# A change to a kernel

A Trainium2 kernel in Tile for eight cores. Each change is traced through the code before it is run; then its result is given, and at the end why.

## The inputs

From the reference program:

~~~python
kernel_name = 'mk_seq_postln_d1_jaxref_r4_49c945'
_drawn_inputs = setup_float32
def setup_float32(seed: int=0):
    np.random.seed(seed)
    _w = jnp.asarray
    def _L0_attn_setup():
        import jax, jax.numpy as jnp
        import numpy as np
        DIM_MODEL = 512
        DQK = 64
        DV = 64
        NUM_HEADS = 32
        NUM_GROUPS = 8
        H_PER_G = NUM_HEADS // NUM_GROUPS
        ROPE_THETA = 10000.0
        RMS_EPS = 1e-06
        def _rope(x):
            d = x.shape[-1]
            s = x.shape[-2]
            inv_freq = 1.0 / ROPE_THETA ** (jnp.arange(0, d, 2, dtype=jnp.float32) / d)
            ang = jnp.arange(s, dtype=jnp.float32)[:, None] * inv_freq[None, :]
            cos, sin = (jnp.cos(ang), jnp.sin(ang))
            x1, x2 = (x[..., :d // 2], x[..., d // 2:])
            return jnp.concatenate([x1 * cos - x2 * sin, x2 * cos + x1 * sin], axis=-1)
        key = jax.random.key(0)
        k1, k2, k3 = jax.random.split(key, 3)
        b, s = (2, 512)
        concat = NUM_HEADS * DQK + NUM_GROUPS * (DQK + DV)
        x = jax.random.normal(k1, (b, s, DIM_MODEL), dtype=jnp.float32)
        w_in = jax.random.normal(k2, (concat, DIM_MODEL), dtype=jnp.float32) * DIM_MODEL ** (-0.5)
        w_out = jax.random.normal(k3, (DIM_MODEL, NUM_HEADS * DV), dtype=jnp.float32) * (NUM_HEADS * DV) ** (-0.5)
        rms_w = jnp.ones((DIM_MODEL,), dtype=jnp.float32)
        return {'x': x, 'w_in': w_in, 'w_out': w_out, 'rms_w': rms_w}
    _L0_attn_in = _L0_attn_setup()
    def _L0_ffn_setup():
        import jax, jax.numpy as jnp
        import numpy as np
        def ternary_quantize(t, threshold, scale):
            return jnp.where(t > threshold, scale, jnp.where(t < -threshold, -scale, 0.0)).astype(t.dtype)
        key = jax.random.key(0)
        k1, k2, k3 = jax.random.split(key, 3)
        B, S, D = (4, 1024, 512)
        x = jax.random.normal(k1, (B, S, D), dtype=jnp.float32)
        weight = jax.random.normal(k2, (D, D), dtype=jnp.float32) * 0.02
        rram_variation = jax.random.normal(k3, (D, D), dtype=jnp.float32) * 0.05
        return {'x': x, 'weight': weight, 'rram_variation': rram_variation}
    _L0_ffn_in = _L0_ffn_setup()
    _d = {'L0_attn_x': _L0_attn_in['x'], 'L0_attn_w_in': _L0_attn_in['w_in'], 'L0_attn_w_out': _L0_attn_in['w_out'], 'L0_attn_rms_w': _L0_attn_in['rms_w'], 'L0_ffn_weight': _L0_ffn_in['weight'], 'L0_ffn_rram_variation': _L0_ffn_in['rram_variation']}
    _x0 = _d['L0_attn_x']
    _d['L0_attn_x'] = jax.random.normal(jax.random.fold_in(jax.random.key(0), 1), (2, 1024, 512), dtype=_x0.dtype)
    del _x0
    return _d
def setup_float32(seed=0):
    import zlib
    import numpy as np
    out = dict(_drawn_inputs(seed))
    spreads = {'L0_attn_rms_w': (1.0, 0.2)}
    factors = {}
    for name, (base, spread) in spreads.items():
        noise = np.random.default_rng([zlib.crc32(name.encode()), seed]).standard_normal(out[name].shape)
        drawn = base * np.exp(spread * noise) if base else spread * noise
        out[name] = jnp.asarray(drawn.astype(out[name].dtype))
    for name, factor in factors.items():
        out[name] = (out[name] * factor).astype(out[name].dtype)
    return out
def setup_inputs():
    return {k: jnp.asarray(v).astype(jnp.bfloat16) for k, v in setup_float32(0).items()}
~~~

## The kernel

This version passes the check below.

~~~python
import numpy as np
import ml_dtypes
from concourse import mybir, bass
from concourse.libnrt import (PhysicalAddress, get_dma_mask_from_physical, logical_to_physical_core_id)
ET = mybir.EngineType
SAFE = 1e18
AF = mybir.ActivationFunctionType
OP = mybir.AluOpType
BF = mybir.dt.bfloat16
F32 = mybir.dt.float32
bf16 = ml_dtypes.bfloat16
def input_shard_spec():
    return {
        "L0_attn_x": ("core_a", None, None),
        "L0_attn_w_out": (None, ("core_b", "hbm")),
    }
def _peer(arm, r):
    lg = arm.logical - arm.logical % 8 + r
    ph = logical_to_physical_core_id(lg, arm.node_id_4, trn_type="TRN2")
    pa = PhysicalAddress.from_phys(ph, node_id=arm.node_id_4)
    return pa, get_dma_mask_from_physical(int(arm) % 128, ph)
def _pick(mask, lo, n):
    e = [k for k in range(16) if mask >> k & 1]
    return sum(1 << k for k in e[lo:lo + n])
def _tables():
    d, s = 64, 1024
    inv = 1.0 / 10000.0 ** (np.arange(0, d, 2, dtype=np.float32) / d)
    ang = np.arange(s, dtype=np.float32)[:, None] * inv[None, :].astype(np.float32)
    cos, sin = np.cos(ang).T, np.sin(ang).T
    c = np.concatenate([cos] * 4, 0)
    sn = np.concatenate([-sin, sin, -sin, sin], 0)
    ident = np.eye(128, dtype=np.float32)
    rot = np.zeros((128, 128), np.float32)
    for m in range(128):
        rot[m ^ 32, m] = 1.0
    half = (np.arange(128)[:, None] // 64 == np.arange(128)[None, :] // 64).astype(np.float32)
    pair = 0.25 * (np.arange(128)[:, None] % 32 == np.arange(128)[None, :] % 32)
    return c.astype(bf16), sn.astype(bf16), np.concatenate([ident, rot, 2 * ident, half], 1).astype(bf16), pair.astype(np.float32)
def kernel(tc, ins, outs):
    nc = tc.nc
    x, w_in, w_out = ins["L0_attn_x"], ins["L0_attn_w_in"], ins["L0_attn_w_out"]
    rms_w, fw, fv = ins["L0_attn_rms_w"], ins["L0_ffn_weight"], ins["L0_ffn_rram_variation"]
    out = outs[0]
    tcos, tsin, tmat, tpair = _tables()
    dcos = nc.inline_tensor(tcos, name="tcos")
    dsin = nc.inline_tensor(tsin, name="tsin")
    dmat = nc.inline_tensor(tmat, name="tmat")
    dpair = nc.inline_tensor(tpair, name="tpair")
    def mm(o, l, r, start, stop):
        nc.tensor.matmul(o, lhsT=l, rhs=r, start=start, stop=stop, skip_group_check=True)
    with (
        tc.tile_pool(name="const", bufs=1) as cp,
        tc.tile_pool(name="work", bufs=2) as wp,
        tc.tile_pool(name="psS", bufs=2, space=bass.MemoryType.PSUM) as psS,
        tc.tile_pool(name="psO", bufs=2, space=bass.MemoryType.PSUM) as psO,
        tc.tile_pool(name="psM", bufs=2, space=bass.MemoryType.PSUM) as psM,
        tc.manual_schedule(engines={ET.PE, ET.Activation, ET.SP, ET.Pool, ET.DVE}),
    ):
        xT = cp.tile([128, 4, 1024], BF, name="xT")
        wraw = cp.tile([128, 4, 768], BF, name="wraw")
        rw = cp.tile([128, 4], BF, name="rw")
        mats = cp.tile([128, 512], BF, name="mats")
        ident, rotm, ident2, half = (mats[:, i * 128:(i + 1) * 128] for i in range(4))
        cosT = cp.tile([128, 1024], BF, name="cosT")
        sinT = cp.tile([128, 1024], BF, name="sinT")
        x0 = cp.tile([128, 2, 512], BF, name="x0")
        nc.scalar.dma_start(out=mats[:], in_=dmat[:, :])
        nc.scalar.dma_start(out=x0[:], in_=x[0, 0:256, :].rearrange("(j p) m -> p j m", p=128))
        sq4 = nc.sync.partition_id() % 4
        nc.sync.dma_start_transpose(out=wraw[:, :, 512:640], in_=w_in[bass.ds(sq4 * 128 + 2048, 128), :])
        nc.sync.dma_start_transpose(out=wraw[:, :, 0:512], in_=w_in[bass.ds(sq4 * 512, 512), :])
        nc.sync.dma_start_transpose(out=wraw[:, :, 640:768], in_=w_in[bass.ds(sq4 * 128 + 2560, 128), :])
        nc.scalar.dma_start(out=rw[:], in_=rms_w[:].rearrange("(k p) -> p k", p=128))
        nc.scalar.dma_start(out=cosT[:, 0:256], in_=dcos[:, 0:256])
        nc.scalar.dma_start(out=sinT[:, 0:256], in_=dsin[:, 0:256])
        nc.scalar.preload_act_table_set("natural_log_exp_and_others")
        for b in range(1, 4):
            nc.sync.dma_start_transpose(out=xT[:, :, b * 256:(b + 1) * 256], in_=x[0, b * 256:(b + 1) * 256, :])
        nc.sync.dma_start(out=cosT[:, 256:1024], in_=dcos[:, 256:1024])
        nc.sync.dma_start(out=sinT[:, 256:1024], in_=dsin[:, 256:1024])
        woT = cp.tile([128, 4, 512], BF, name="woT")
        fT = cp.tile([128, 4, 512], BF, name="fT")
        vT = cp.tile([128, 4, 512], BF, name="vT")
        nc.sync.dma_start_transpose(out=woT[:], in_=w_out[:, :])
        nc.sync.dma_start_transpose(out=fT[:], in_=fw[:, :])
        nc.sync.dma_start_transpose(out=vT[:], in_=fv[:, :])
        pair = cp.tile([128, 128], F32, name="pair")
        xres = [cp.tile([128, 128 if e == 2 else 512], BF, name=f"xres{e}") for e in range(3)]
        def load_res():
            nc.sync.dma_start(out=pair[:], in_=dpair[:, :])
            nc.sync.dma_start(out=xres[0][:], in_=x[0, bass.ds(sq4 * 128, 128), :])
            for t in range(3):
                nc.sync.dma_start(out=xres[1][32 * t:32 * t + 32, :], in_=x[0, bass.ds(sq4 * 32 + 512 + 128 * t, 32), :])
            for o in range(4):
                nc.sync.dma_start(out=xres[2][32 * o:32 * o + 32, :],
                                  in_=x[0, bass.ds(sq4 * 32 + 896, 32), o * 128:(o + 1) * 128])
        eps6 = cp.tile([128, 1], F32, name="eps6")
        nc.vector.memset(eps6[:], 1e-6)
        eps5 = cp.tile([128, 1], F32, name="eps5")
        nc.vector.memset(eps5[:], 1e-5)
        ln33 = cp.tile([128, 1], F32, name="ln33")
        nc.vector.memset(ln33[:], float(np.log(0.33)))
        ones = cp.tile([128, 128], BF, name="ones")
        nc.vector.memset(ones[:], 1.0)
        zeros = cp.tile([128, 512], BF, name="zeros")
        nc.vector.memset(zeros[:], 0.0)
        v1 = cp.tile([128, 8, 2, 65], BF, name="v1")
        nc.vector.memset(v1[:, :, :, 64:65], 1.0)
        rcv = [cp.tile([128, 4, 128 if e == 2 else 512], BF, name=f"rcv{e}") for e in range(3)]
        g = [cp.tile([128, (8, 6, 2)[e], 512], BF, name=f"g{e}") for e in range(3)]
        wT = cp.tile([128, 6, 4, 128], BF, name="wT")
        qk = cp.tile([128, 5, 1024], BF, name="qk")
        ob = cp.tile([128, 8, 512], BF, name="ob")
        oT = cp.tile([128, 4, 1024], BF, name="oT")
        wfT = cp.tile([128, 4, 512], BF, name="wfT")
        rb, cs, s4s, qss, qrs = {}, {}, {}, {}, {}
        def clear(e):
            nc.gpsimd.memset(g[e][:], 0.0)
        def scale_w(f):
            if f in (0, 5):
                o, i = wT[:, f], wraw[:, :, 512 + 128 * (f // 5):640 + 128 * (f // 5)]
                (nc.gpsimd if f == 5 else nc.vector).tensor_tensor(
                    out=o, in0=i, in1=rw[:].unsqueeze(2).to_broadcast([128, 4, 128]), op=OP.mult)
            else:
                (nc.gpsimd if f == 4 else nc.vector).tensor_tensor(out=wT[:, f].rearrange("p k (g d) -> p k g d", g=2),
                                        in0=wraw[:, :, 0:512].rearrange("p k (g h d) -> p h k g d", g=2, h=4)[:, f - 1],
                                        in1=rw[:].unsqueeze(2).unsqueeze(3).to_broadcast([128, 4, 2, 64]), op=OP.mult)
        def prep0(b):
            bs = slice(b * 256, (b + 1) * 256)
            sq = wp.tile([128, 4, 256], BF, name="sq")
            if b == 0:
                pt = psM.tile([128, 4, 256], BF, name="ptx", tag="M")
                for j in range(2):
                    for k in range(4):
                        nc.tensor.transpose(pt[:, k, j * 128:(j + 1) * 128], x0[:, j, k * 128:(k + 1) * 128], ident)
                nc.vector.tensor_copy(out=xT[:, :, bs], in_=pt[:])
                nc.scalar.activation(out=sq[:], in_=pt[:], func=AF.Square)
                s4s[b] = sq
                return
            nc.scalar.activation(out=sq[:], in_=xT[:, :, bs], func=AF.Square)
            s2 = wp.tile([128, 2, 256], BF, name="s2")
            nc.vector.tensor_tensor(out=s2[:], in0=sq[:, 0:2, :], in1=sq[:, 2:4, :], op=OP.add)
            s4 = wp.tile([128, 1, 256], BF, name="s4")
            nc.vector.tensor_tensor(out=s4[:], in0=s2[:, 0:1, :], in1=s2[:, 1:2, :], op=OP.add)
            s4s[b] = s4
        def prep1(b):
            bs = slice(b * 256, (b + 1) * 256)
            s4 = s4s.pop(b)
            nk = s4.shape[1]
            ps = psM.tile([128, 258], F32, name="pss", tag="M")
            for k in range(nk):
                mm(ps[:, 0:256], ones[:], s4[:, k, :], k == 0, k == nk - 1)
            for j in range(2):
                for k in range(nk):
                    mm(ps[:, 256 + j:257 + j], s4[:, k, j * 128:(j + 1) * 128], ones[:, 0:1], k == 0, k == nk - 1)
            lr = wp.tile([128, 258], F32, name="lr")
            nc.scalar.activation(out=lr[:], in_=ps[:], func=AF.Ln, scale=1.0 / 512, bias=eps6[:])
            r = cp.tile([128, 258], F32, name=f"rb{b}")
            nc.scalar.activation(out=r[:], in_=lr[:], func=AF.Exp, scale=-0.5)
            c = cp.tile([128, 2, 256], BF, name=f"cs{b}")
            eng = nc.gpsimd if b else nc.vector
            eng.tensor_tensor(out=c[:, 0, :], in0=cosT[:, bs], in1=r[:, 0:256], op=OP.mult)
            eng.tensor_tensor(out=c[:, 1, :], in0=sinT[:, bs], in1=r[:, 0:256], op=OP.mult)
            rb[b], cs[b] = r, c
        early = {}
        def proj(b, f0, n, part=None):
            bs = slice(b * 256, (b + 1) * 256)
            ps = early.pop(b, None)
            done = int(ps is not None)
            if not done:
                ps = psM.tile([128, 512], F32, name="ps", tag="M")
            for j in range(done, part or n):
                for k in range(4):
                    mm(ps[:, j * 256:(j + 1) * 256], wT[:, f0 + j, k, :], xT[:, k, bs], k == 0, k == 3)
            if part:
                early[b] = ps
                return
            if n == 1:
                for j in range(2):
                    for k in range(4):
                        mm(ps[:, 256 + j * 128:384 + j * 128], xT[:, k, b * 256 + j * 128:b * 256 + (j + 1) * 128],
                           wT[:, 5, k, :], k == 0, k == 3)
            if b not in qss:
                qss[b] = wp.tile([128, 5, 256], BF, name="qs")
            nc.scalar.copy(out=qss[b][:, f0:f0 + n, :], in_=ps[:, 0:n * 256].rearrange("p (j t) -> p j t", j=n))
            if n == 1:
                for j in range(2):
                    nc.vector.tensor_scalar(out=v1[:, 2 * b + j, :, 0:64],
                                            in0=ps[:, 256 + j * 128:384 + j * 128].rearrange("p (g d) -> p g d", g=2),
                                            scalar1=rb[b][:, 256 + j:257 + j], scalar2=None, op0=OP.mult)
        def rotate(b):
            qrs[b] = wp.tile([128, 5, 256], BF, name="qr")
            for i in range(4):
                nc.sync.dma_start(out=qrs[b][32 * i:32 * i + 32], in_=qss[b][32 * (i ^ 1):32 * (i ^ 1) + 32])
        def rope(b, f0, n):
            bs = slice(b * 256, (b + 1) * 256)
            qs = qss[b][:, f0:f0 + n, :]
            if b in qrs:
                pr = qrs[b][:, f0:f0 + n, :]
            else:
                pt = psM.tile([128, 512], F32, name="pr", tag="M")
                mm(pt[:, 0:n * 256], rotm, qs.rearrange("p j t -> p (j t)"), True, True)
                pr = pt[:, 0:n * 256].rearrange("p (j t) -> p j t", j=n)
            c = cs[b]
            cb = c[:, 0, :].unsqueeze(1).to_broadcast([128, n, 256])
            sb = c[:, 1, :].unsqueeze(1).to_broadcast([128, n, 256])
            t1 = wp.tile([128, 5, 256], BF, name="t1")
            nc.vector.tensor_tensor(out=t1[:, 0:n], in0=qs, in1=cb, op=OP.mult)
            t2 = wp.tile([128, 5, 256], BF, name="t2")
            nc.vector.tensor_tensor(out=t2[:, 0:n], in0=pr, in1=sb, op=OP.mult)
            nc.vector.tensor_tensor(out=qk[:, f0:f0 + n, bs], in0=t1[:, 0:n], in1=t2[:, 0:n], op=OP.add)
        fu = {}
        def ffn_weights(i):
            a, step = divmod(i, 5)
            f, o = fT[:, a, :], wfT[:, a, :]
            if step == 0:
                fu[a] = [wp.tile([128, 512], BF, name=n) for n in ("ft", "fu")]
            t, u = fu[a]
            if step == 0:
                nc.vector.tensor_scalar(out=t[:], in0=f, scalar1=0.2, scalar2=None, op0=OP.is_gt)
            elif step == 1:
                nc.vector.tensor_scalar(out=u[:], in0=f, scalar1=-0.2, scalar2=None, op0=OP.is_lt)
            elif step == 2:
                nc.vector.tensor_tensor(out=u[:], in0=u[:], in1=t[:], op=OP.subtract)
            elif step == 3:
                nc.vector.tensor_scalar(out=t[:], in0=vT[:, a, :], scalar1=-1 / 0.6, scalar2=None, op0=OP.mult)
            else:
                nc.vector.tensor_tensor(out=o, in0=u[:], in1=t[:], op=OP.add)
        chunks = ((0, 2), (2, 2), (4, 2), (6, 1), (7, 1))
        its = []
        for c, (b0, nb) in enumerate(chunks):
            for h in range(4):
                if nb == 2:
                    its += [(c, h, (b0, b0 + 1), i == 0, i == c) for i, b0 in enumerate([2 * c] + list(range(0, 2 * c, 2)))]
                else:
                    n0 = b0 - 4
                    its += [(c, h, (b0,) + tuple(range(n0)), True, False), (c, h, tuple(range(n0, b0)), False, True)]
        P, po = {}, {}
        rls = cp.tile([128, 8, 4, 2], F32, name="rls")
        def qk_it(n):
            c, h, kbs, diag, last = its[n]
            b0, nb = chunks[c]
            s = psS.tile([128, 2, 512], F32, name="s", tag="S")
            m = 0
            for j, kb in enumerate(kbs):
                q0 = 128 if kb == b0 + 1 else 0
                w = nb * 128 - q0
                for gg in range(2):
                    sl = slice(64 * gg, 64 * gg + 64)
                    mm(s[:, gg, m:m + w], qk[sl, 0, kb * 128:(kb + 1) * 128],
                       qk[sl, 1 + h, b0 * 128 + q0:(b0 + nb) * 128], True, True)
                m += w
            p = wp.tile([128, 2, 512], BF, name="p", bufs=5)
            nc.scalar.activation(out=p[:, :, 0:m], in_=s[:, :, 0:m], func=AF.Exp, scale=0.125)
            if diag:
                if nb == 2:
                    pd = p[:].rearrange("p g (s q) -> p g s q", s=2)[:, :, :, 0:128]
                    pat = [[0, 2], [0, 2], [1, 128]]
                else:
                    pd, pat = p[:, :, 0:128], [[0, 2], [1, 128]]
                nc.gpsimd.affine_select(out=pd, in_=pd, pattern=pat, base=0,
                                        channel_multiplier=-1, compare_op=OP.is_ge, fill=0.0)
            P[n] = p
        def pv_it(n):
            c, h, kbs, diag, last = its[n]
            b0, nb = chunks[c]
            if diag:
                po[c, h] = psO.tile([128, 2, 2, 65], F32, name="po")
            p = P.pop(n)
            first = diag
            m = 0
            for kb in kbs:
                skip = kb == b0 + 1
                for gg in range(2):
                    for qb in range(skip, nb):
                        col = m + (qb - skip) * 128
                        mm(po[c, h][:, gg, qb, :], p[:, gg, col:col + 128], v1[:, kb, gg, :], first, last)
                        first = False
                m += (nb - skip) * 128
            if last:
                o = po.pop((c, h))
                rl = rls[:, b0:b0 + nb, h, :].rearrange("p q (g o) -> p g q o", o=1)
                nc.vector.reciprocal(out=rl, in_=o[:, :, 0:nb, 64:65])
                nc.vector.tensor_tensor(
                    out=ob[:, b0:b0 + nb, :].rearrange("p q (g h d) -> p g q h d", g=2, h=4)[:, :, :, h, :],
                    in0=o[:, :, 0:nb, 0:64], in1=rl.to_broadcast([128, 2, nb, 64]), op=OP.mult)
        cnt = cp.tile([128, 3], mybir.dt.int32, name="cnt")
        parts = ((0, 4), (4, 7), (7, 8))
        def check(i):
            a, b = parts[i]
            v = rls[:, a:b].rearrange("p t h g -> p (t h g)")
            ok = wp.tile([128, 32], F32, name="ok")[:, 0:8 * (b - a)]
            nc.vector.tensor_scalar(out=ok, in0=v, scalar1=SAFE, scalar2=None, op0=OP.is_le)
            nc.vector.scalar_tensor_tensor(out=ok, in0=v, scalar=1 / SAFE, in1=ok, op0=OP.is_ge, op1=OP.mult)
            safe = wp.tile([128, 1], BF, name="safe")
            nc.vector.tensor_reduce(out=safe[:], in_=ok, axis=mybir.AxisListType.X, op=OP.min)
            go["safe"] = safe
        def vote(i):
            n = (psS if i == 2 else psM).tile([128, 1], F32, name="n", tag="S" if i == 2 else "M")
            mm(n[:], ones[:], go["safe"][:], True, True)
            nc.vector.tensor_copy(out=cnt[:, i:i + 1], in_=n[:])
        def fence(i):
            ta, tb = parts[i]
            rv = nc.values_load(cnt[0:1, i:i + 1], min_val=0, max_val=128)
            with tc.If(rv < 128, preferred_fallthrough_block=False):
                mask = wraw[:].rearrange("p a b -> p (a b)")[:, 0:1920]
                nc.vector.memset(mask, 0.0)
                nc.gpsimd.affine_select(out=mask, in_=mask, pattern=[[-1, 1920]], base=896, channel_multiplier=1,
                                        compare_op=OP.is_ge, fill=-3e38)
                kz = xT[:, 0:2, :]
                nc.vector.memset(kz, 0.0)
                for gg in range(2):
                    sl = slice(64 * gg, 64 * gg + 64)
                    nc.vector.tensor_copy(out=kz[sl, gg, :], in_=qk[sl, 0, :])
                with tc.For_i(ta, tb, 1) as t:
                    with tc.For_i(0, 4, 1) as h:
                        for gg in range(2):
                            s = psS.tile([128, 1024], F32, name="s", tag="S")
                            for k0 in (0, 512):
                                mm(s[:, k0:k0 + 512], qk[:, bass.ds(h + 1, 1), bass.ds(t * 128, 128)], kz[:, gg, k0:k0 + 512], True, True)
                            sc = wp.tile([128, 1024], F32, name="sc", bufs=1)
                            nc.vector.tensor_tensor(out=sc[:], in0=s[:], in1=mask[:, bass.ds(896 - t * 128, 1024)], op=OP.add)
                            mx = wp.tile([128, 1], F32, name="mx")
                            nc.vector.reduce_max(out=mx[:], in_=sc[:], axis=mybir.AxisListType.X)
                            nc.vector.tensor_scalar(out=mx[:], in0=mx[:], scalar1=-0.125, scalar2=None, op0=OP.mult)
                            pr = wp.tile([128, 1024], BF, name="ps_", bufs=1)
                            l = wp.tile([128, 1], F32, name="l")
                            nc.scalar.activation(out=pr[:], in_=sc[:], func=AF.Exp, scale=0.125, bias=mx[:], accum_out=l[:])
                            pt = psM.tile([128, 8, 128], BF, name="ptl", tag="M")
                            for k in range(8):
                                nc.tensor.transpose(pt[:, k, :], pr[:, k * 128:(k + 1) * 128], ident)
                            pT = wp.tile([128, 8, 128], BF, name="pT", bufs=1)
                            nc.vector.tensor_copy(out=pT[:], in_=pt[:])
                            o = psM.tile([128, 64], F32, name="o", tag="M")
                            for k in range(8):
                                mm(o[:], pT[:, k, :], v1[:, k, gg, 0:64], k == 0, k == 7)
                            nc.vector.reciprocal(out=l[:], in_=l[:])
                            nc.vector.tensor_scalar(out=ob[:, bass.ds(t, 1), bass.ds(h * 64 + gg * 256, 64)], in0=o[:].unsqueeze(1),
                                                    scalar1=l[:], scalar2=None, op0=OP.mult)
                for k in range(4):
                    with tc.For_i(ta, tb, 1) as t:
                        pt = psM.tile([128, 128], BF, name="ptt", tag="M")
                        nc.tensor.transpose(pt[:], ob[:, bass.ds(t, 1), k * 128:(k + 1) * 128], ident)
                        nc.vector.tensor_copy(out=oT[:, k, bass.ds(t * 128, 128)], in_=pt[:])
                with tc.For_i(ta, tb, 1) as t:
                    ps = psM.tile([128, 512], F32, name="pw", tag="M")
                    for k in range(4):
                        mm(ps[:], oT[:, k, bass.ds(t * 128, 128)], woT[:, k, :], k == 0, k == 3)
                    nc.vector.tensor_copy(out=snd[i][:, bass.ds(t - ta, 1), :], in_=ps[:].unsqueeze(1))
        def turn(c, hp, pool=psM, tag="M"):
            b0, nb = chunks[c]
            pt = pool.tile([128, 2, 256], BF, name="pt", tag=tag)
            for gg in range(2):
                for qb in range(nb):
                    o = gg * 256 + hp * 128
                    nc.tensor.transpose(pt[:, gg, qb * 128:(qb + 1) * 128], ob[:, b0 + qb, o:o + 128], ident)
            nc.vector.tensor_copy(out=oT[:].rearrange("p (g hp) t -> p hp g t", g=2)[:, hp, :, b0 * 128:(b0 + nb) * 128],
                                  in_=pt[:, :, 0:nb * 128])
        def stats(z, n, split, res):
            st = wp.tile([128, 6], F32, name="st")
            nc.vector.bn_stats(out=st[:n], in_=z)
            mv = wp.tile([128, 2], F32, name="mv")
            nc.vector.bn_aggr(out=mv[:n], in_=st[:n])
            lv = wp.tile([128, 1], F32, name="lv")
            if not split:
                nc.scalar.activation(out=lv[:n], in_=mv[:n, 1:2], func=AF.Ln, bias=eps5[:n])
                res.extend([mv[:n, 0:1], lv])
                return
            nc.vector.scalar_tensor_tensor(out=mv[:, 1:2], in0=mv[:, 0:1], scalar=mv[:, 0:1], in1=mv[:, 1:2],
                                           op0=OP.mult, op1=OP.add)
            pm = psM.tile([128, 2], F32, name="pm", tag="M")
            mm(pm[:], pair[:], mv[:], True, True)
            yield
            m2 = wp.tile([128, 2], F32, name="m2")
            nc.vector.tensor_copy(out=m2[:], in_=pm[:])
            nv = wp.tile([128, 1], F32, name="nv")
            nc.vector.scalar_tensor_tensor(out=nv[:], in0=m2[:, 0:1], scalar=m2[:, 0:1], in1=m2[:, 1:2],
                                           op0=OP.mult, op1=OP.subtract)
            nc.scalar.activation(out=lv[:], in_=nv[:], func=AF.Ln, scale=-1.0, bias=eps5[:])
            res.extend([m2[:, 0:1], lv])
        with tc.tile_pool(name="keep", bufs=1) as kp:
          go = {}
          snd = {}
          for i in range(3):
              go[f"K{i}"], go[f"V{i}"], go[f"F{i}"] = (lambda f=f, i=i: f(i) for f in (check, vote, fence))
          def run(tokens):
            for t in tokens.split():
                f, arg = t[0], t[1:]
                if f == "q":
                    qk_it(int(arg))
                elif f == "p":
                    pv_it(int(arg))
                elif f in "ABC":
                    proj(int(arg), 2 * "ABC".index(f), 2 if f != "C" else 1)
                elif f in "abc":
                    rope(int(arg), 2 * "abc".index(f), 2 if f != "c" else 1)
                elif f == "R":
                    rotate(int(arg))
                elif f == "r":
                    rope(int(arg), 0, 5)
                elif f == "W":
                    pw = psM.tile([128, 512], F32, name="pw", tag="M")
                    for _ in range(int(arg)):
                        mm(pw[:], ones[:], zeros[:], True, True)
                elif f == "Z":
                    clear(int(arg))
                elif f == "H":
                    with tc.high_priority(offset=int(arg.split(":")[0])):
                        run(arg.split(":")[1].replace(",", " "))
                elif f == "k":
                    proj(int(arg), 0, 2, 1)
                elif t == "L":
                    load_res()
                elif f == "w":
                    scale_w(int(arg))
                elif f == "s":
                    prep0(int(arg))
                elif f == "S":
                    prep1(int(arg))
                elif f == "f":
                    ffn_weights(int(arg))
                elif f == "T":
                    turn(int(arg[0]), int(arg[1]))
                else:
                    go[t]()
          run("Z0 W4 s0 w0 W3 k0 w1 w2 w4 w5 Z2 Z1 w3 S0 A0 B0 a0 s1 C0 S1 b0 A1 s2 c0 B1 q0 C1 R1 q1 s3 S2 A2 q2 q3 r1 p0 p1 B2 C2 R2 p2 p3 S3")
          run("q4 q5 A3 q6 q7 p4 p5 B3 q8 q9 r2 p6 p7 C3 R3 L q10 q11 p8 p9 T00 T01 q12 q13 p10 p11 r3")
          with tc.collective(replica_groups=[list(range(8))],
                             shared_outs=[t[:] for t in rcv + g], sems=6) as cc:
            def part0(e, t, ks=(0, 2, 1, 3)):
                t0 = (0, 512, 896)[e] + t * 128
                nh = 2 if e == 2 else 1
                if (e, t) not in go:
                    go[e, t] = [psM.tile([128, 512], F32, name="pw", tag="M") for _ in range(nh)]
                w = 512 // nh
                for k in ks:
                    for i, ps in enumerate(go[e, t]):
                        mm(ps[:, 0:w], oT[:, k, t0:t0 + 128], woT[:, k, i * w:(i + 1) * w], k == 0, k == 3)
            def part1(e, t, eng):
                if e not in snd:
                    snd[e] = kp.tile([128, (4, 3, 1)[e], 512], BF, name=f"snd{e}")
                ps = go.pop((e, t))
                w = 512 // len(ps)
                for i, p_ in enumerate(ps):
                    (nc.scalar.copy if eng[i] == "a" else nc.vector.tensor_copy)(out=snd[e][:, t, i * w:(i + 1) * w], in_=p_[:, 0:w])
            def send(e):
                for arm in tc.SwitchCoreId([ET.Pool]):
                    me = arm.logical % 8
                    tr = []
                    def put(s, d, pa, mask):
                        tr.append(bass.RemoteDMATransfer(
                            srcs=[bass.Src(s)], dsts=[bass.Dst(d, rid=pa.rid, pnc=pa.pnc, write_sem=cc.sems[e].sem)],
                            dma_engine_mask=mask))
                    for i in range(4):
                        pa, m = _peer(arm, me - me % 4 + i)
                        if e == 0:
                            put(snd[e][:, i, :], rcv[e][:, me % 4, :], pa, _pick(m, 4 * i, 4))
                        elif e == 1:
                            for t in range(3):
                                put(snd[e][32 * i:32 * i + 32, t, :], rcv[e][32 * t:32 * t + 32, me % 4, :], pa,
                                    _pick(m, 4 * i + t, 1))
                        else:
                            for o in range(4):
                                put(snd[e][32 * i:32 * i + 32, 0, o * 128:(o + 1) * 128], rcv[e][32 * o:32 * o + 32, me % 4, :],
                                    pa, _pick(m, 4 * i + o, 1))
                    cc.remote_dma_fused(tr)
            def receive(e):
                cc.wait_inc(cc.sems[e], (16, 12, 16)[e], acquire=[rcv[e][:]], expected_ns=3500)
            def tail(e):
                split = e == 2
                n = 96 if e == 1 else 128
                w = 128 if split else 512
                z = psM.tile([128, 512], F32, name="z", tag="M")[0:n, 0:w]
                mm(z, ident2[0:n, 0:n], xres[e][0:n, :], True, False)
                for i in range(4):
                    mm(z, ident[0:n, 0:n], rcv[e][0:n, i, :], False, i == 3)
                if not split:
                    zs = wp.tile([128, 512], F32, name="zs")[0:n, 0:w]
                    nc.scalar.copy(out=zs, in_=z)
                    z = zs
                yield
                res = []
                yield from stats(z, n, split, res)
                mean, lv = res
                sd = wp.tile([128, 1], F32, name="sd")
                rs = wp.tile([128, 1], F32, name="rs")
                nc.scalar.activation(out=sd[:n], in_=lv[:n], func=AF.Exp, scale=0.5, bias=ln33[:n])
                nc.scalar.activation(out=rs[:n], in_=lv[:n], func=AF.Exp, scale=-0.5)
                yield
                lo = wp.tile([128, 1], F32, name="lo")
                nc.vector.tensor_tensor(out=lo[:n], in0=mean, in1=sd[:n], op=OP.subtract)
                a = wp.tile([128, 512], BF, name="a")[0:n, 0:w]
                nc.vector.tensor_scalar(out=a, in0=z, scalar1=mean, scalar2=sd[:n], op0=OP.subtract, op1=OP.is_gt)
                nq = wp.tile([128, 512], BF, name="nq")[0:n, 0:w]
                nc.vector.scalar_tensor_tensor(out=nq, in0=z, scalar=lo[:n], in1=a, op0=OP.is_lt, op1=OP.subtract)
                x1 = wp.tile([128, 512], F32, name="x1")[0:n, 0:w]
                nc.vector.tensor_scalar(out=x1, in0=z, scalar1=mean, scalar2=rs[:n], op0=OP.subtract, op1=OP.mult)
                if not split:
                    yield
                pt = psM.tile([128, 4, 128], BF, name="pt2", tag="M")
                for k in range(w // 128):
                    nc.tensor.transpose(pt[:, k, 0:n], nq[:, k * 128:(k + 1) * 128], ident[0:n, 0:n])
                if split:
                    yield
                nqT = wp.tile([128, 4, 128], BF, name="nqT")
                nc.vector.tensor_copy(out=nqT[:, 0:w // 128, 0:n], in_=pt[:, 0:w // 128, 0:n])
                if not split:
                    yield
                hp = psM.tile([128, 512], F32, name="hp", tag="M")[0:n, 0:w]
                for k in range(4):
                    if split:
                        for o in range(4):
                            mm(hp[32 * o:32 * o + 32], nqT[:, 0, 32 * k:32 * k + 32], wfT[:, k, o * 128:(o + 1) * 128], k == 0, k == 3)
                    else:
                        mm(hp, nqT[:, k, 0:n], wfT[:, k, :], k == 0, k == 3)
                yield
                z2 = wp.tile([128, 512], F32, name="z2")[0:n, 0:w]
                nc.vector.scalar_tensor_tensor(out=z2, in0=hp, scalar=0.3, in1=x1, op0=OP.mult, op1=OP.add)
                res = []
                if not split:
                    yield
                yield from stats(z2, n, split, res)
                mean, lv = res
                rs = wp.tile([128, 1], F32, name="rs2")
                nc.scalar.activation(out=rs[:n], in_=lv[:n], func=AF.Exp, scale=-0.5)
                yield
                o_ = kp.tile([128, w], BF, name=f"o{e}")
                nc.vector.tensor_scalar(out=o_[0:n], in0=z2, scalar1=mean, scalar2=rs[:n], op0=OP.subtract, op1=OP.mult)
                yield
                n_g = (8, 6, 8)[e]
                for arm in tc.SwitchCoreId([ET.Pool]):
                    me = arm.logical % 8
                    pa, m = _peer(arm, 0)
                    q, b = me % 4, me // 4
                    tr = []
                    def put(s, d, lo_, n_):
                        tr.append(bass.RemoteDMATransfer(
                            srcs=[bass.Src(s)], dsts=[bass.Dst(d, rid=pa.rid, pnc=pa.pnc, write_sem=cc.sems[3 + e].sem)],
                            dma_engine_mask=_pick(m, lo_, n_)))
                    if e == 0:
                        for o in range(2):
                            put(o_[:, o * 256:(o + 1) * 256], g[e][:, me, o * 256:(o + 1) * 256], 4 * o, 4)
                    elif e == 1:
                        for t in range(3):
                            put(o_[32 * t:32 * t + 32, :], g[e][32 * q:32 * q + 32, 3 * b + t, :], 2 * t, 2)
                    else:
                        for o in range(4):
                            put(o_[32 * o:32 * o + 32, :], g[e][32 * q:32 * q + 32, b, o * 128:(o + 1) * 128], 2 * o, 2)
                    cc.remote_dma_fused(tr)
                yield
                for arm in tc.SwitchCoreId([ET.Pool]):
                    if arm.logical % 8 == 0:
                        cc.wait_inc(cc.sems[3 + e], 8 * n_g, acquire=[g[e][:]], expected_ns=3500)
                r0, nt = ((0, 4), (512, 3), (896, 1))[e]
                for b in range(2):
                    nc.sync.dma_start(out=out[b, r0:r0 + nt * 128, :].rearrange("(j p) m -> p j m", p=128),
                                      in_=g[e][:, nt * b:nt * b + nt, :])
            for e in range(3):
                it = tail(e)
                go[f"t{e}"] = lambda it=it: next(it, None)
                go[f"X{e}"] = lambda e=e: send(e)
                go[f"Y{e}"] = lambda e=e: receive(e)
                for t in range(4):
                    go[f"m{e}{t}"] = lambda e=e, t=t: part0(e, t)
                    go[f"e{e}{t}av"] = lambda e=e, t=t: part1(e, t, "av")
                    go[f"e{e}{t}a"] = lambda e=e, t=t: part1(e, t, "a")
                    go[f"e{e}{t}v"] = lambda e=e, t=t: part1(e, t, "v")
            go["g2"] = lambda: part0(2, 0, (0, 2))
            go["G2"] = lambda: part0(2, 0, (1, 3))
            go["U4"] = lambda: turn(4, 1, psS, "S")
            run("K0 q14 q15 p12 p13 T10 T11 f0 f1 q16 q17 f2 f3 m00 e00a p14 p15 V0 f4 f5 f6 m01 e01v q18 q19 f7 m02 e02a p16 p17 f8 f9 m03 e03v q20 q21 F0 X0 p18 q22 f10 f11 p19 q23 f12 f13 "
                "f14 f15 p20 p21 q24 q25 f16 f17 p22 p23 q26 q27 f18 f19 T20 T21 p24 p25 Y0 t0 t0 m10 e10a q28 q29 t0 p26 p27 m11 e11a q30 q31 t0 p28 p29 t0 t0 "
                "q32 q33 t0 p30 p31 K1 q34 q35 t0 p32 T30 T31 V1 p33 t0 q36 m12 e12a q37 F1 X1 p34 p35 t0 q38 q39 T40 p36 p37 Y1 p38 t1 t1 p39 g2 K2 U4 V2 G2 e20av F2 X2 "
                "t1 t1 Y2 t2 t2 t1 t2 t2 t1 t2 t1 t2 t1 t1 t2 t2 t2 t1 " + "t2 " * 7)
~~~

## The check

Each version is built for the chip and then run in the instruction-level simulator with its race detector on. The run must end, and the outputs must be finite and agree with the reference within bounds. A version can fail by a data race, a semaphore race, a deadlock, NaN or inf, wrong values, a read of memory that it has not written, or a refusal by the build. The simulator fills memory that was never written with NaN and refuses most reads of bytes that still belong to an earlier tile. Tile gives a tile its slot at its first write; tiles of one tag take their slots in the order in which the code first writes them, while other ready work may be reordered; a deadlock over slots is found when the kernel is built.

## Change 1, to the kernel above

~~~diff
--- before.py
+++ after.py
@@ -368,7 +368,7 @@
                 return
             nc.vector.scalar_tensor_tensor(out=mv[:, 1:2], in0=mv[:, 0:1], scalar=mv[:, 0:1], in1=mv[:, 1:2],
                                            op0=OP.mult, op1=OP.add)
-            pm = psM.tile([128, 2], F32, name="pm", tag="M")
+            pm = psO.tile([128, 2], F32, name="pm", tag="po")
             mm(pm[:], pair[:], mv[:], True, True)
             yield
             m2 = wp.tile([128, 2], F32, name="m2")
@@ -470,7 +470,7 @@
                 split = e == 2
                 n = 96 if e == 1 else 128
                 w = 128 if split else 512
-                z = psM.tile([128, 512], F32, name="z", tag="M")[0:n, 0:w]
+                z = (psS if split else psM).tile([128, 512], F32, name="z", tag="S" if split else "M")[0:n, 0:w]
                 mm(z, ident2[0:n, 0:n], xres[e][0:n, :], True, False)
                 for i in range(4):
                     mm(z, ident[0:n, 0:n], rcv[e][0:n, i, :], False, i == 3)
@@ -493,8 +493,6 @@
                 nc.vector.tensor_scalar(out=a, in0=z, scalar1=mean, scalar2=sd[:n], op0=OP.subtract, op1=OP.is_gt)
                 nq = wp.tile([128, 512], BF, name="nq")[0:n, 0:w]
                 nc.vector.scalar_tensor_tensor(out=nq, in0=z, scalar=lo[:n], in1=a, op0=OP.is_lt, op1=OP.subtract)
-                x1 = wp.tile([128, 512], F32, name="x1")[0:n, 0:w]
-                nc.vector.tensor_scalar(out=x1, in0=z, scalar1=mean, scalar2=rs[:n], op0=OP.subtract, op1=OP.mult)
                 if not split:
                     yield
                 pt = psM.tile([128, 4, 128], BF, name="pt2", tag="M")
@@ -506,7 +504,9 @@
                 nc.vector.tensor_copy(out=nqT[:, 0:w // 128, 0:n], in_=pt[:, 0:w // 128, 0:n])
                 if not split:
                     yield
-                hp = psM.tile([128, 512], F32, name="hp", tag="M")[0:n, 0:w]
+                x1 = wp.tile([128, 512], F32, name="x1")[0:n, 0:w]
+                nc.vector.tensor_scalar(out=x1, in0=z, scalar1=mean, scalar2=rs[:n], op0=OP.subtract, op1=OP.mult)
+                hp = (psS if split else psM).tile([128, 512], F32, name="hp", tag="S" if split else "M")[0:n, 0:w]
                 for k in range(4):
                     if split:
                         for o in range(4):
@@ -570,5 +570,5 @@
             go["U4"] = lambda: turn(4, 1, psS, "S")
             run("K0 q14 q15 p12 p13 T10 T11 f0 f1 q16 q17 f2 f3 m00 e00a p14 p15 V0 f4 f5 f6 m01 e01v q18 q19 f7 m02 e02a p16 p17 f8 f9 m03 e03v q20 q21 F0 X0 p18 q22 f10 f11 p19 q23 f12 f13 "
                 "f14 f15 p20 p21 q24 q25 f16 f17 p22 p23 q26 q27 f18 f19 T20 T21 p24 p25 Y0 t0 t0 m10 e10a q28 q29 t0 p26 p27 m11 e11a q30 q31 t0 p28 p29 t0 t0 "
-                "q32 q33 t0 p30 p31 K1 q34 q35 t0 p32 T30 T31 V1 p33 t0 q36 m12 e12a q37 F1 X1 p34 p35 t0 q38 q39 T40 p36 p37 Y1 p38 t1 t1 p39 g2 K2 U4 V2 G2 e20av F2 X2 "
-                "t1 t1 Y2 t2 t2 t1 t2 t2 t1 t2 t1 t2 t1 t1 t2 t2 t2 t1 " + "t2 " * 7)
+                "q32 q33 t0 p30 p31 K1 q34 q35 t0 p32 T30 T31 V1 t0 p33 m12 e12v F1 X1 q36 q37 p34 p35 t0 q38 q39 T40 p36 p37 p38 p39 g2 K2 U4 V2 G2 e20av F2 X2 "
+                "Y1 t1 t1 t1 Y2 t2 t2 t1 t1 t2 t2 t1 t2 t1 t2 t1 t1 t2 t2 t2 t1 " + "t2 " * 7)
~~~

### Trace

1. The diff in order.
   - `stats`: `pm` moves from psM tag "M" to psO tag "po".
   - `tail`: `z` goes to psS tag "S" when split (e=2), otherwise stays on "M".
   - `x1` leaves its place after `nq` and is issued just before `hp`.
   - `hp` goes to "S" when split.
   - Tokens: the ninth `t0` precedes p33; m12, e12v, F1 and X1 precede q36; Y1 moves behind X2; t1 and t2 interleave differently.

2. PSUM space. "S" holds 2 slots of [128,2,512] F32, which is 4 banks. "po" holds 2 of 1040 bytes, 2 banks. "M" holds 2, giving 8 in all. Does `tag="po"` share with `name="po"`, or open two more banks? `rcv = [cp.tile(..., name=f"rcv{e}") ...]` in a bufs=1 pool has three tiles alive together, so an untagged tile is keyed by its name. The tag is shared and the total stays 8.

3. Calls of each tail.
   - Unsplit: 1 z and zs; 2 stats, sd, rs; 3 lo, a, nq; 4 pt, nqT; 5 x1, hp; 6 z2; 7 stats, rs2; 8 o_; 9 send; 10 wait and store.
   - Split: 1 z; 2 stats to pm; 3 m2, sd, rs; 4 a, nq, pt; 5 nqT, x1, hp; 6 z2 and pm; 7 the rest and rs2; 8 o_; 9 send; 10 store.
   - Tokens: t0 occurs 2+1+1+2+1+1+1+1 = 10 times. t1 occurs 3+2+1+1+2+1 = 10. t2 occurs 9+7 = 16, and `next(it, None)` absorbs the extras.

4. New order at the end: Y1, t1.1-3, Y2, t2.1-2, t1.4-5, t2.3-4, t1.6, t2.5, t1.7, t2.6, t1.8-9, t2.7-9, t1.10, t2.10.

5. Can "M" deadlock with two slots? g2 takes both, and e20av empties both before F2. t1.1's z is copied to zs in the same call. t1.4's pt2 is read in the same call. t1.5's hp is alive until t1.6, and t2.4's pt2 until t2.5: two at most, and no third first write falls between. Closed.

6. Can "S" deadlock? U4's tile and the vote tile are copied out at once. t2.1's z is alive until x1 in t2.5; hp is then the second slot and is read in t2.6. Even with z still held, hp finds a slot.

7. "po": p39 ends the last attention tile. pm lives t2.2 to t2.3, then t2.6 to t2.7.

8. The longer lives in `wp`, bufs=2.
   - zs of t1 lives to t1.5 with no second user.
   - mv: t1.2 to t1.5, beside t2.2's, which ends at the pm matmul. Later t1.7 to t1.8 runs beside t2.6's. Two each time.
   - rs: t1.2 to t1.5, then t2.3 to t2.5.
   - m2: t2.3 to t2.5, then t2.7.
   - x1: t1.5-6 and t2.5-6. z2: t1.6-8 and t2.6-8, two alive.
   - For t0 every partner tile of these tags is absent or finished. No slot waits on a later reader.

9. Does x1 still see the same values? `mean` and `rs` are rebound only afterwards (`res = []`, `rs2`), and `z` is not rebound between the two places. For split, z is PSUM and is VectorE's only PSUM tensor input; mean and rs are pointer scalars in SBUF. Legal, same arithmetic.

10. hp writes four column tiles into one bank, each with its own start at k==0. The Trainium skill's PSUM page says the clearing covers only the quadrants written, so the groups stay independent; z lies in another slot.

11. m12 reads oT at 768, block 6, written by T30 and T31 after p31 finished chunk 3 (items 24-31). `e12v` is registered in `go`, and snd[1] exists from e10a. F1 reads cnt from V1. At F1 only P[34] and P[35] are open, of five p slots; both "M" slots are free for its pt and o. q36 and q37 later touch qk, which the fence only reads. T40 follows p35, so heads 0 and 1 of block 7 are in ob.

12. Y1 after X2: can cores wait in a ring? Y1 needs the peers' X1, which each issues ahead of any wait on Y1. Y2 needs X2, also ahead. t0.10 on core 0 needs every t0.9, before X1. t1.10 needs every t1.9, behind Y1 and Y2. Semaphores and counts (16, 12, 16) are unchanged and separate per e. z of t1 reads rcv[1] after Y1.

13. The riskiest new access is hp in "S" while z occupies the other slot; x1 issued ahead of hp and the two-slot count close it. No fault was met in the lines printed, so the forecast is a pass.

Verdict before the run: it passes the check (chance of passing: 88 in 100).

### Result

The version passed the check.

## Why change 1 passed

A near version deadlocked:

~~~text
concourse.bass_interp.DeadlockException: Deadlock detected!
Tile pt2_4129 (needed by I-4130, InstMatmult from kernel.py::500) is waiting for a slot of tag 'M' of pool 'psM' (bufs=2); all of that tag's slots are held by pm_4127, z_4115.
If the tiles on a line above must be live at the same time, raise bufs= for their tag or give some of them another tag.
Core 0, ins I-4131, InstMatmult from kernel.py::500 deadlocked waiting for instruction I-4130, InstMatmult from kernel.py::500 to start in instruction I-4131
Core 0, ins I-4132, InstMatmult from kernel.py::500 deadlocked waiting for instruction I-4130, InstMatmult from kernel.py::500 to start in instruction I-4132
[cut]
~~~

From that version to this one:

~~~diff
--- before.py
+++ after.py
@@ -369,5 +369,5 @@
             nc.vector.scalar_tensor_tensor(out=mv[:, 1:2], in0=mv[:, 0:1], scalar=mv[:, 0:1], in1=mv[:, 1:2],
                                            op0=OP.mult, op1=OP.add)
-            pm = psM.tile([128, 2], F32, name="pm", tag="M")
+            pm = psO.tile([128, 2], F32, name="pm", tag="po")
             mm(pm[:], pair[:], mv[:], True, True)
             yield
@@ -471,5 +471,5 @@
                 n = 96 if e == 1 else 128
                 w = 128 if split else 512
-                z = psM.tile([128, 512], F32, name="z", tag="M")[0:n, 0:w]
+                z = (psS if split else psM).tile([128, 512], F32, name="z", tag="S" if split else "M")[0:n, 0:w]
                 mm(z, ident2[0:n, 0:n], xres[e][0:n, :], True, False)
                 for i in range(4):
@@ -507,5 +507,5 @@
                 x1 = wp.tile([128, 512], F32, name="x1")[0:n, 0:w]
                 nc.vector.tensor_scalar(out=x1, in0=z, scalar1=mean, scalar2=rs[:n], op0=OP.subtract, op1=OP.mult)
-                hp = psM.tile([128, 512], F32, name="hp", tag="M")[0:n, 0:w]
+                hp = (psS if split else psM).tile([128, 512], F32, name="hp", tag="S" if split else "M")[0:n, 0:w]
                 for k in range(4):
                     if split:
~~~

The place most easily broken is the first write of tail 1's `pt2` in its fourth call. The tokens run `t2 t2 t1 t1 t2 t2`, so tail 2 has just written `z` and `pm`. Both are still live: `z` until `x1`, which the change moved into t2.5, and `pm` until `nc.vector.tensor_copy(out=m2[:], in_=pm[:])` in t2.3.

The near version differs only in where tiles are tagged. There both came from tag "M" with bufs=2, and the message says `pt2_4129` waits while "all of that tag's slots are held by pm_4127, z_4115". `pm` exists only in the split tail. The `pt2` is likely tail 1's, since tail 2's own `pt2` is written after the `m2` copy. That copy, the reader that would free `pm`, comes later in the code than tail 1's `pt2` and `nqT`. PE and DVE are under `tc.manual_schedule`, so likely it cannot run ahead.

In the passing version `pm = psO.tile([128, 2], F32, name="pm", tag="po")` and the split `z` on "S" leave both "M" slots free. Attention's last "po" tile ends at p39 and U4's "S" tile is copied out at once.

The rule, stated by the message, is that simultaneously live tiles of one tag need that many slots. Either move alone would free one slot here; not run.

On a chip. No chip run of this version is shown, and a pass in the simulator leaves that open.

The trace in hindsight. The forecast was right. Steps 4 and 5 decided it: they write out the order t2.1-2, t1.4-5, t2.3-4 and find at most two live tiles on "M". Steps 6 and 7 then place `z` on "S" and `pm` on "po" with room. Recounted, the call lists, the 10, 10 and 16 tokens, the 1040 bytes and the items 24-31 all agree with the code. 

The result settles step 2's inference that `tag="po"` shares the slots of the tile named "po"; two further banks would not have fitted beside the eight. Step 13 ranks another access as riskiest, while the near run shows the tight spot was t1.4's `pt2`, which step 5 had closed.

To carry over. When a change makes a PSUM tile live longer or interleaves two generators' calls, list for each tag the tiles still live at every first write in token order, and compare that with `bufs`.
